# A change to a kernel

A Trainium2 kernel in Tile for eight cores. Each change is traced through the code before it is run; then its result is given, and at the end why.

## The inputs

From the reference program:

~~~python
kernel_name = 'mk_decoder_postln_d1_seqx_r4_a57417'
~~~

The reference program's inputs, by name, type and shape, before any split over the cores:

~~~text
x: bfloat16 [16, 256, 256]
ctx_1024: bfloat16 [16, 77, 256]
L0_attn_w_qkv: bfloat16 [768, 256]
L0_attn_w_out: bfloat16 [256, 256]
L0_attn_b_out: bfloat16 [256]
L0_xattn_Wq: bfloat16 [256, 256]
L0_xattn_bq: bfloat16 [256]
L0_xattn_Wk: bfloat16 [256, 256]
L0_xattn_bk: bfloat16 [256]
L0_xattn_Wv: bfloat16 [256, 256]
L0_xattn_bv: bfloat16 [256]
L0_ffn_ln1_weight: bfloat16 [256]
L0_ffn_ln1_bias: bfloat16 [256]
L0_ffn_ln2_weight: bfloat16 [256]
L0_ffn_ln2_bias: bfloat16 [256]
L0_ffn_qkv_weight: bfloat16 [384, 256]
L0_ffn_proj_weight: bfloat16 [256, 256]
L0_ffn_router_weight: bfloat16 [8, 256]
L0_ffn_moe_w1: bfloat16 [8, 256, 512]
L0_ffn_moe_w2: bfloat16 [8, 512, 256]
~~~

## The kernel

This version passes the check below. Parts that the changes do not touch are left out, as marked.

~~~python
# ... lines 1 to 4 stand in the diff
BF = mybir.dt.bfloat16
F32 = mybir.dt.float32
U32 = mybir.dt.uint32
AF = mybir.ActivationFunctionType
ALU = mybir.AluOpType
AX = mybir.AxisListType
EPS = 1e-5
ALL = [list(range(8))]
def input_shard_spec():
    b = ("core_a", "core_b", "hbm")
    return {"x": (b, None, None), "ctx_1024": (b, None, None)}
def _constants():
    p = np.arange(128)
    ident = np.eye(128)
    hmask = (p[:, None] // 16 == p[None, :] // 16).astype(np.float64)
    neg = np.zeros((128, 128))
    neg[:16, :] = np.where(p[:16, None] > (p % 16)[None, :], -1e30, 0.0)
    hot = np.zeros((128, 256))
    hot[:16, :] = np.arange(16)[:, None] == (np.arange(256)[None, :] % 16)
    cb = np.concatenate([hmask, neg, hot], 1).astype(ml_dtypes.bfloat16)
    eps = np.tile(np.array([[EPS, EPS * EPS, 1e-6, -1.0]]), (128, 1))
    iota = np.tile(np.arange(8)[None, :], (128, 1))
    cf = np.concatenate([eps, iota], 1).astype(np.float32)
    return ident.astype(ml_dtypes.bfloat16), cb, cf
def kernel(tc, ins, outs):
    nc = tc.nc
    out = outs[0]
    V, A, T, P, SP = nc.vector, nc.scalar, nc.tensor, nc.gpsimd, nc.sync
    id_np, cb_np, cf_np = _constants()
    id_d = nc.inline_tensor(id_np, name="id_tab")
    cb_d = nc.inline_tensor(cb_np, name="cb_tab")
    cf_d = nc.inline_tensor(cf_np, name="cf_tab")
    with (
        tc.sbuf_pool(name="sb", bufs=1) as sb,
        tc.sbuf_pool(name="wk", bufs=2) as wk,
# ... lines 40 to 48 stand in the diff
        def psB(name, shape, dt=F32):
            turn[0] += 1
            return (psY if turn[0] % 5 in (2, 4) else psH)(name, shape, dt)
        t_in = sb.tile
        ident_t = t_in([128, 128], BF, name="ident")
        x_sb = t_in([128, 2, 2, 256], BF, name="x_sb")
        wkv = t_in([128, 4, 256], BF, name="wkv")
        wqq = t_in([128, 2, 256], BF, name="wqq")
        cb = t_in([128, 512], BF, name="cb")
        cf = t_in([128, 12], F32, name="cf")
        ctx = t_in([77, 2, 256], BF, name="ctx")
        wq = t_in([128, 2, 256], BF, name="wq")
        wkk = t_in([128, 2, 256], BF, name="wkk")
        wv = t_in([128, 2, 256], BF, name="wv")
        wo = t_in([128, 2, 256], BF, name="wo")
        vec = t_in([10, 128], BF, name="vec")
        brow = t_in([1, 2, 256], BF, name="brow")
        wf = t_in([128, 3, 256], BF, name="wf")
        wp = t_in([128, 2, 256], BF, name="wp")
# ... lines 68 to 72 left out
        A.dma_start(out=ident_t[:], in_=id_d[:, :])
        SP.dma_start(out=x_sb[:, 0], in_=ins["x"][:, 0:128, :].rearrange("s p c -> p s c"))
        A.dma_start(out=wkv[:], in_=rows("L0_attn_w_qkv")[:, 2:6])
        SP.dma_start(out=x_sb[:, 1], in_=ins["x"][:, 128:256, :].rearrange("s p c -> p s c"))
        A.dma_start(out=wqq[:], in_=rows("L0_attn_w_qkv")[:, 0:2])
# ... lines 78 to 80 left out
        SP.dma_start(out=wkk[:], in_=rows("L0_xattn_Wk"))
        SP.dma_start(out=wq[:], in_=rows("L0_xattn_Wq"))
        SP.dma_start(out=ctx[:], in_=ins["ctx_1024"].rearrange("s k c -> k s c"))
        P.dma_start(out=brow[:, 0, :], in_=ins["L0_attn_b_out"].rearrange("(o c) -> o c", o=1))
        for i, k in enumerate(["L0_xattn_bq", "L0_ffn_ln1_weight", "L0_ffn_ln1_bias", "L0_ffn_ln2_weight", "L0_ffn_ln2_bias"]):
            P.dma_start(out=vec[2 * i:2 * i + 2, :], in_=ins[k].rearrange("(t p) -> t p", p=128))
        P.dma_start(out=brow[:, 1, :], in_=ins["L0_xattn_bv"].rearrange("(o c) -> o c", o=1))
        SP.dma_start(out=wv[:], in_=rows("L0_xattn_Wv"))
        SP.dma_start(out=wf[:], in_=rows("L0_ffn_qkv_weight"))
        SP.dma_start(out=wp[:], in_=rows("L0_ffn_proj_weight"))
# ... lines 91 to 110 left out
        P.memset(mhalf[:], -0.5)
        ebase = t_in([128, 8], F32, name="ebase")
        P.memset(ebase[:], float(np.e))
        identf_t = t_in([128, 128], F32, name="identf")
        P.tensor_copy(identf_t[:], ident)
        identf = identf_t[:]
        pw = psA("pw", [128, 256])
        for i in range(14):
            T.matmul(pw[:], wz[:, 0:128], wz[:], start=True, stop=True)
        Q = range(4)
        nr = [t_in([128, 256], BF, name=f"nr{q}") for q in Q]
        xr = [t_in([128, 256], F32, name=f"xr{q}") for q in Q]
        every = [t_in([128, 8, 256], BF, name=f"every{q}") for q in Q]
        zrow = t_in([1, 128], BF, name="zrow")
        P.memset(zrow[:], 0.0)
        ev = [0]
        def evac(o, i):
# ... lines 128 to 130 left out
            else:
                A.copy(o, i)
        with tc.collective(
            replica_groups=ALL,
            shared_outs=[t[:] for t in (*nr, *xr, *every)],
            sems=12,
        ) as cc:
            xT = t_in([128, 2, 512], BF, name="xT")
            for h in range(2):
                pt = psA("pt", [128, 2, 256], BF)
                for s in range(2):
                    for kt in range(2):
                        T.transpose(pt[:, kt, s * 128:(s + 1) * 128], x_sb[:, h, s, kt * 128:(kt + 1) * 128], ident)
                evac(xT[:, :, h * 256:(h + 1) * 256], pt[:])
            wkvT = t_in([128, 2, 512], BF, name="wkvT")
            for kt in range(2):
                pt = psB("ptw", [128, 512], BF)
                for o in range(4):
                    T.transpose(pt[:, o * 128:(o + 1) * 128], wkv[:, o, kt * 128:(kt + 1) * 128], ident)
                evac(wkvT[:, kt, :], pt[:])
            wqT = t_in([128, 2, 256], BF, name="wqT")
            pt = psB("ptw", [128, 2, 256], BF)
            for kt in range(2):
                for o in range(2):
                    T.transpose(pt[:, kt, o * 128:(o + 1) * 128], wqq[:, o, kt * 128:(kt + 1) * 128], ident)
            evac(wqT[:], pt[:])
            def elu1(dst, src):
                e = wk.tile([128, 512], BF, name="elu_e", tag="elu_e")
                A.activation(e[:], src, AF.Exp, bias=neg1)
                V.scalar_tensor_tensor(dst, e[:], 1.0, src, ALU.min, ALU.max)
# ... lines 161 to 163 left out
            for h in range(2):
                pk = psB("pk", [128, 512])
                T.matmul(pk[:], ones, onest[0:1, :], start=True, stop=False, skip_group_check=True)
                for s in range(2):
                    t = (2 * h + s) * 128
                    for kt in range(2):
                        T.matmul(pk[:, s * 256:(s + 1) * 256], xT[:, kt, t:t + 128], wkvT[:, kt, 0:256], start=False, stop=kt == 1, skip_group_check=True)
                elu1(k_sb[h][:].rearrange("p s c -> p (s c)"), pk[:])
            for h in range(2):
                pvv = psA("pvv", [128, 2, 256])
# ... lines 174 to 178 left out
            for hh in range(2):
                pq = psB("pq", [128, 512])
                T.matmul(pq[:], ones, onest[0:1, :], start=True, stop=False)
                for kt in range(2):
                    T.matmul(pq[:], wqT[:, kt, hh * 128:(hh + 1) * 128], xT[:, kt, :], start=False, stop=kt == 1)
                elu1(qT[:, hh, :], pq[:])
            pks = psA("pks", [128, 4, 128])
            pkv = psA("pkv", [128, 4, 128])
            for dst, rhs in ((pks, None), (pkv, v_sb)):
                for s in range(2):
                    for hh in range(2):
                        c = slice(hh * 128, (hh + 1) * 128)
                        for h in range(2):
                            r = onest[:, 0:128] if rhs is None else rhs[h][:, s, c]
# ... lines 193 to 195 left out
            V.tensor_tensor(ksm[:], pks[:], hmask.unsqueeze(1).to_broadcast([128, 4, 128]), ALU.mult)
            V.tensor_tensor(kvm[:], pkv[:], hmask.unsqueeze(1).to_broadcast([128, 4, 128]), ALU.mult)
            woT = t_in([128, 2, 256], BF, name="woT")
            wvT = t_in([128, 2, 256], BF, name="wvT")
            def transposed(src, dst):
                pt = psB("ptw", [128, 2, 256], BF)
                for kt in range(2):
                    for o in range(2):
                        T.transpose(pt[:, kt, o * 128:(o + 1) * 128], src[:, o, kt * 128:(kt + 1) * 128], ident)
                evac(dst[:], pt[:])
            transposed(wo, woT)
            ctxT = t_in([128, 2, 154], BF, name="ctxT")
            pt = psB("ptw", [128, 2, 2, 78], BF)
            for kt in range(2):
                for s in range(2):
                    T.transpose(pt[:, kt, s, 0:77], ctx[:, s, kt * 128:(kt + 1) * 128], ident[0:77, 0:77])
            evac(ctxT[:].rearrange("p a (s k) -> p a s k", s=2), pt[:, :, :, 0:77])
            vT = t_in([128, 10], F32, name="vT")
            vTb = t_in([128, 10], BF, name="vTb")
            pt = psB("ptw", [128, 10], BF)
            T.transpose(pt[:], vec[:, :], ident[0:10, 0:10])
            V.tensor_copy(vTb[:], pt[:])
            V.tensor_copy(vT[:], pt[:])
            mth = t_in([128, 2, 256], BF, name="mth")
            mtl = t_in([128, 2, 256], BF, name="mtl")
            pm = psB("pm", [128, 2, 256])
            for ct in range(2):
                for d in range(2):
# ... lines 224 to 258 stand in the diff
                mv = wk.tile([128, n, 2], F32, name="mv" + nm, tag="mv", bufs=6)
                for i, src in enumerate(srcs):
# ... lines 261 to 266 stand in the diff
            vh = t_in([77, 2, 256], BF, name="vh")
# ... lines 268 to 411 stand in the diff
            wpT = t_in([64, 4, 256], BF, name="wpT")
# ... lines 413 to 429 stand in the diff
                            pt[:, 0:256].rearrange("p (j ih i d) -> p ih i j d", j=4, ih=2, i=2)[:, ih],
                            AF.Copy, scale=0.25,
# ... lines 432 to 459 stand in the diff
            def pow_rstd(mv, nm):
                ve = wk.tile([128, 1], F32, name="ve" + nm, tag="ve" + nm)
                r = wk.tile([128, 1], F32, name="r" + nm, tag="r" + nm)
                V.tensor_scalar(ve[:], mv[:, 0, 1:2], EPS, None, ALU.add)
                P.tensor_tensor(r[:], ve[:], mhalf[:, 0:1], ALU.pow)
                return r
            def act_rstd(mv, nm):
                r = wk.tile([128, 1], F32, name="r" + nm, tag="r" + nm)
# ... lines 468 to 653 stand in the diff
                r = pow_rstd(mv, "4")
                V.tensor_scalar(fo[:], acc[q][:], mv[:, 0, 0:1], r[:], ALU.subtract, ALU.mult)
                sem = cc.sems[8 + q]
                cc.remote_dma_broadcast_einops(every[q][:], fo[:], remote_sem=sem, repeat="R p c -> S p R c")
                cc.wait_inc(sem, 16, acquire=[every[q][:]])
# ... lines 659 to 695 stand in the diff
~~~

## The check

Each version is built for the chip and then run in the instruction-level simulator with its race detector on. The run must end, and the outputs must be finite and agree with the reference within bounds. A version can fail by a data race, a semaphore race, a deadlock, NaN or inf, wrong values, a read of memory that it has not written, or a refusal by the build. The simulator fills memory that was never written with NaN and refuses most reads of bytes that still belong to an earlier tile. Tile gives a tile its slot at its first write; tiles of one tag take their slots in the order in which the code first writes them, while other ready work may be reordered; a deadlock over slots is found when the kernel is built.

## Change 1, to the kernel above

~~~diff
--- before.py
+++ after.py
@@ -1,4 +1,3 @@
-import heapq
 import numpy as np
 import ml_dtypes
 from concourse import mybir, bass
@@ -40,9 +39,9 @@
         tc.psum_pool(name="ps", bufs=1) as pp,
     ):
         def psA(name, shape, dt=F32):
-            return pp.tile(shape, dt, tag="A", bufs=3, name=name)
+            return pp.tile(shape, dt, tag="A", bufs=4, name=name)
         def psH(name, shape, dt=F32):
-            return pp.tile(shape, dt, tag="H", bufs=3, name=name)
+            return pp.tile(shape, dt, tag="H", bufs=2, name=name)
         def psY(name, shape, dt=F32):
             return pp.tile(shape, dt, tag="Y", bufs=2, name=name)
         turn = [0]
@@ -224,35 +223,47 @@
                     T.matmul(pm[:, ct, :], wkk[:, d, ct * 128:(ct + 1) * 128], wq[:, d, :], start=d == 0, stop=d == 1)
             A.copy(mth[:], pm[:])
             V.tensor_tensor(mtl[:], pm[:], mth[:], ALU.subtract)
-            puv = psB("puv", [128, 2])
-            for ct in range(2):
-                for d in range(2):
-                    T.matmul(puv[:, ct:ct + 1], wkk[:, d, ct * 128:(ct + 1) * 128], vTb[:, d:d + 1], start=d == 0, stop=d == 1)
             vvh = t_in([128, 2], BF, name="vvh")
             vvl = t_in([128, 2], BF, name="vvl")
-            V.tensor_copy(vvh[:], puv[:])
-            V.tensor_tensor(vvl[:], puv[:], vvh[:], ALU.subtract)
             gh = t_in([128, 2, 154], BF, name="gh")
             gl = t_in([128, 2, 154], BF, name="gl")
-            pg = psB("pg", [128, 2, 154])
-            for ct in range(2):
-                n = 0
-                for w in (mth, mtl):
-                    for c2 in range(2):
-                        T.matmul(pg[:, ct, :], w[:, c2, ct * 128:(ct + 1) * 128], ctxT[:, c2, :], start=n == 0, stop=n == 3)
-                        n += 1
-            A.copy(gh[:], pg[:])
-            V.tensor_tensor(gl[:], pg[:], gh[:], ALU.subtract)
-            pr = psB("pr", [1, 154])
-            n = 0
-            for w in (vvh, vvl):
-                for c2 in range(2):
-                    T.matmul(pr[:], w[:, c2:c2 + 1], ctxT[:, c2, :], start=n == 0, stop=n == 3)
-                    n += 1
             vrh = t_in([1, 154], BF, name="vrh")
             vrl = t_in([1, 154], BF, name="vrl")
-            V.tensor_copy(vrh[:], pr[:])
-            V.tensor_tensor(vrl[:], pr[:], vrh[:], ALU.subtract)
+            held_banks, outs_held = [0], [0]
+            def psC(name, shape, dt=F32):
+                held_banks[0] += 1
+                return psA(name, shape, dt)
+            def release(n=1):
+                held_banks[0] -= n
+            def key_prep():
+                yield "P", 1.15, 0.17
+                puv = psB("puv", [128, 2])
+                for ct in range(2):
+                    for d in range(2):
+                        T.matmul(puv[:, ct:ct + 1], wkk[:, d, ct * 128:(ct + 1) * 128], vTb[:, d:d + 1], start=d == 0, stop=d == 1)
+                pg = psB("pg", [128, 2, 154])
+                for ct in range(2):
+                    n = 0
+                    for w in (mth, mtl):
+                        for c2 in range(2):
+                            T.matmul(pg[:, ct, :], w[:, c2, ct * 128:(ct + 1) * 128], ctxT[:, c2, :], start=n == 0, stop=n == 3)
+                            n += 1
+                yield "A", 0.31, 0.17
+                A.copy(gh[:], pg[:])
+                yield "D", 0.6, 0.17
+                V.tensor_copy(vvh[:], puv[:])
+                V.tensor_tensor(gl[:], pg[:], gh[:], ALU.subtract)
+                V.tensor_tensor(vvl[:], puv[:], vvh[:], ALU.subtract)
+                yield "P", 0.5, 0.17
+                pr = psB("pr", [1, 154])
+                n = 0
+                for w in (vvh, vvl):
+                    for c2 in range(2):
+                        T.matmul(pr[:], w[:, c2:c2 + 1], ctxT[:, c2, :], start=n == 0, stop=n == 3)
+                        n += 1
+                yield "D", 0.55, 0.17
+                V.tensor_copy(vrh[:], pr[:])
+                V.tensor_tensor(vrl[:], pr[:], vrh[:], ALU.subtract)
             def moments(srcs, nm):
                 n = len(srcs)
                 st = wk.tile([128, n, 6], F32, name="st" + nm, tag="st", bufs=4)
@@ -261,6 +272,14 @@
                     V.bn_stats(st[:, i, :], src)
                     V.bn_aggr(mv[:, i, :], st[:, i, :])
                 return mv
+            def stats(src, nm):
+                st = wk.tile([128, 6], F32, name="st" + nm, tag="st", bufs=4)
+                mv = wk.tile([128, 1, 2], F32, name="mv" + nm, tag="mv", bufs=6)
+                yield "D", 0.34, 0.13
+                V.bn_stats(st[:], src)
+                yield "D", 0.08, 0.16
+                V.bn_aggr(mv[:, 0, :], st[:])
+                return mv
             x2f = t_in([128, 4, 256], F32, name="x2f")
             ns = [t_in([128, 256], BF, name=f"ns{q}") for q in Q]
             xs = [t_in([128, 256], F32, name=f"xs{q}") for q in Q]
@@ -268,144 +287,156 @@
             vl = t_in([77, 2, 256], BF, name="vl")
             vf = t_in([77, 2, 256], F32, name="vf")
             def value_prep():
+                yield "P", 0.43, 0.17
                 pt = psY("ptw", [128, 2, 256], BF)
                 for kt in range(2):
                     for o in range(2):
                         T.transpose(pt[:, kt, o * 128:(o + 1) * 128], wv[:, o, kt * 128:(kt + 1) * 128], ident)
-                yield 0.6
+                yield "A", 0.48, 0.17
                 A.copy(wvT[:], pt[:])
-                yield 0.7
                 pv = psY("pv", [77, 2, 256])
                 for s in range(2):
+                    yield "P", 0.6, 0.0
                     for c2 in range(2):
                         T.matmul(pv[:, s, :], ctxT[:, c2, s * 77:(s + 1) * 77], wvT[:, c2, :], start=c2 == 0, stop=False)
                     T.matmul(pv[:, s, :], onest[0:1, 0:77], brow[:, 1, :], start=False, stop=True)
-                yield 1.3
+                yield "A", 0.48, 0.17
                 A.copy(vf[:], pv[:])
                 P.tensor_copy(vh[:], vf[:])
                 P.tensor_tensor(vl[:], vf[:], vh[:], ALU.subtract)
-                yield 1.0
             def send(dst, src, sem):
                 cc.remote_dma_broadcast_einops(dst[:], src[:], remote_sem=sem, rearrange="R (u S) c -> S (R u) c")
                 cc.wait_inc(sem, 16, acquire=[dst[:]])
             oT = [t_in([128, 2, 128], BF, name=f"oT{q}") for q in Q]
             def linear(q, ps):
                 h, o = q // 2, q % 2 * 64
+                yield "P", 0.3, 0.17
                 pdn = ps("pdn", [128, 2, 2, 2, 64])
                 for i, m in enumerate((ksm, kvm)):
                     for hh in range(2):
                         for s in range(2):
                             t = (2 * h + s) * 128 + o
                             T.matmul(pdn[:, i, hh, s, :], m[:, 2 * s + hh, :], qT[:, hh, t:t + 64], start=True, stop=True)
-                yield 0.4
+                yield "A", 0.8, 0.16
                 z = wk.tile([128, 256], F32, name="z", tag="z")
                 A.activation(z[:], pdn[:, 0].rearrange("p a s t -> p (a s t)"), AF.Ln, bias=eps6)
                 A.activation(z[:], z[:], AF.Exp, scale=-1.0)
-                yield 0.85
+                yield "D", 0.34, 0.17
                 V.tensor_tensor(oT[q][:].rearrange("p a t -> p (a t)"), pdn[:, 1].rearrange("p a s t -> p (a s t)"), z[:], ALU.mult)
-                yield 0.5
-            def stage2(q, ps):
+            def stage2(q):
                 h, o = q // 2, q % 2 * 64
                 late = q >= 2
-                py = ps("py", [128, 256])
+                yield "P", 0.65, (0.0 if q else 1.2), 1
+                py = psC("py", [128, 256])
                 T.matmul(py[:], ones, brow[:, 0, :], start=True, stop=False, skip_group_check=True)
                 for s in range(2):
                     T.matmul(py[64 * s:64 * s + 64, :], ident[:, o:o + 64], x_sb[:, h, s, :], start=False, stop=False, skip_group_check=True)
+                yield "P", 0.43, 0.19
                 for hh in range(2):
                     T.matmul(py[:], oT[q][:, hh, :], woT[:, hh, :], start=False, stop=hh == 1, skip_group_check=True)
-                yield 0.6
                 yy = py
                 if late:
+                    yield "A", 0.27, 0.17
                     yy = wk.tile([128, 256], F32, name="yf", tag="yf")
                     A.copy(yy[:], py[:])
-                    yield 0.6
-                mv = moments([yy[:]], "1")
-                yield 0.6
+                    release()
+                mv = yield from stats(yy[:], "1")
                 r = wk.tile([128, 1], F32, name="r1", tag="r1", bufs=4)
                 if late:
+                    yield "G", 2.0, 0.17
                     ve = wk.tile([128, 1], F32, name="ve1", tag="ve1")
                     P.tensor_scalar(ve[:], mv[:, 0, 1:2], EPS, None, ALU.add)
                     P.tensor_tensor(r[:], ve[:], mhalf[:, 0:1], ALU.pow)
                     P.tensor_scalar(x2f[:, q, :], yy[:], mv[:, 0, 0:1], r[:], ALU.subtract, ALU.mult)
-                    yield 2.4
                 else:
+                    yield "A", 0.43, 0.15
                     A.activation(r[:], mv[:, 0, 1:2], AF.Ln, bias=eps1)
                     A.activation(r[:], r[:], AF.Exp, scale=-0.5)
-                    yield 0.5
+                    yield "D", 0.45, 0.13
                     V.tensor_scalar(x2f[:, q, :], py[:], mv[:, 0, 0:1], r[:], ALU.subtract, ALU.mult)
-                    yield 0.6
-                px = ps("px", [128, 2, 128])
+                    release()
+                yield "P", 0.43, 0.19, 1
+                px = psC("px", [128, 2, 128])
                 for kt in range(2):
                     T.transpose(px[:, kt, :], x2f[:, q, kt * 128:(kt + 1) * 128], identf)
-                yield 0.6
+                yield "A", 0.27, 0.14
                 xh = wk.tile([128, 2, 128], BF, name="xh", tag="xh")
                 xl = wk.tile([128, 2, 128], BF, name="xl", tag="xl")
                 A.copy(xh[:], px[:])
-                yield 0.4
+                yield "D", 0.34, -0.34
                 V.tensor_tensor(xl[:], px[:], xh[:], ALU.subtract)
-                pc = ps("pc", [128, 80])
+                release()
+                yield "P", 0.75, 0.0, 1
+                pc = psC("pc", [128, 80])
                 T.matmul(pc[:, 0:77], zrow[:], onest[0:1, 0:77], start=True, stop=False, skip_group_check=True)
                 for s in range(2):
                     for w in (vrh, vrl):
                         T.matmul(pc[64 * s:64 * s + 64, 0:77], ones[:, 0:64], w[:, s * 77:(s + 1) * 77], start=False, stop=False, skip_group_check=True)
                 for a, g in ((xh, gh), (xh, gl), (xl, gh)):
+                    if a is xl:
+                        yield "P", 0.26, 0.19
                     for s in range(2):
                         for kt in range(2):
                             T.matmul(pc[64 * s:64 * s + 64, 0:77], a[:, kt, 64 * s:64 * s + 64], g[:, kt, s * 77:(s + 1) * 77], start=False, stop=a is xl and kt == 1, skip_group_check=True)
-                yield 0.9
+                yield "D", 0.14, 0.15
                 nmx = wk.tile([128, 1], F32, name="nmx", tag="nmx")
                 V.tensor_reduce(nmx[:], pc[:, 0:77], AX.X, ALU.max, negate=True)
-                yield 0.3
                 pe = wk.tile([128, 77], BF, name="pe", tag="pe")
                 sm = wk.tile([128, 1], F32, name="sm", tag="sm")
                 if late:
                     tf = wk.tile([128, 77], F32, name="tf", tag="tf")
                     P.tensor_scalar(nmx[:], nmx[:], -0.5, None, ALU.mult)
+                    yield "A", 0.5, 0.6
                     A.activation(tf[:], pc[:, 0:77], AF.Tanh, bias=nmx[:], scale=-0.5)
                     P.tensor_scalar(tf[:], tf[:], 1.0, None, ALU.add)
-                    yield 1.2
+                    release()
+                    yield "D", 0.55, 0.13
                     V.reciprocal(tf[:], tf[:])
+                    yield "D", 0.3, 0.15
                     V.tensor_scalar(pe[:], tf[:], -0.5, None, ALU.add)
                     V.tensor_reduce(sm[:], tf[:], AX.X, ALU.add)
-                    V.tensor_scalar(sm[:], sm[:], -38.5, None, ALU.add)
-                    yield 1.1
                 else:
+                    yield "A", 0.31, 0.15
                     A.activation(pe[:], pc[:, 0:77], AF.Exp, bias=nmx[:], accum_out=sm[:])
-                    yield 0.45
-                rs = wk.tile([128, 1], F32, name="rsm", tag="rsm")
-                V.reciprocal(rs[:], sm[:])
-                ppt = ps("ppt", [77, 128], BF)
+                    release()
+                yield "P", 0.11, 0.19, 1
+                ppt = psC("ppt", [77, 128], BF)
                 T.transpose(ppt[:], pe[:], ident)
-                yield 0.25
+                yield "D", 0.13, 0.13
                 pT = wk.tile([77, 128], BF, name="pT", tag="pT")
                 V.tensor_copy(pT[:], ppt[:])
-                yield 0.25
-                po = ps("po", [128, 256])
+                release()
+                yield "P", 0.5, 0.19, 1
+                po = psC("po", [128, 256])
                 for s in range(2):
                     T.matmul(po[64 * s:64 * s + 64, :], pT[:, 64 * s:64 * s + 64], vh[:, s, :], start=True, stop=False, skip_group_check=True)
                     T.matmul(po[64 * s:64 * s + 64, :], pT[:, 64 * s:64 * s + 64], vl[:, s, :], start=False, stop=True, skip_group_check=True)
-                yield 0.65
+                yield "D", 0.4, 0.13
+                rs = wk.tile([128, 1], F32, name="rsm", tag="rsm")
+                if late:
+                    V.tensor_scalar(sm[:], sm[:], -38.5, None, ALU.add)
+                V.reciprocal(rs[:], sm[:])
                 y2 = wk.tile([128, 256], F32, name="y2", tag="y2")
                 V.scalar_tensor_tensor(y2[:], po[:], rs[:], x2f[:, q, :], ALU.mult, ALU.add)
-                mv = moments([y2[:]], "2")
-                yield 0.9
+                release()
+                mv = yield from stats(y2[:], "2")
                 r = wk.tile([128, 2], F32, name="r2", tag="r2", bufs=4)
                 if late:
+                    yield "G", 1.0, 0.17
                     ve = wk.tile([128, 2], F32, name="ve2", tag="ve2")
                     P.tensor_scalar(ve[:, 1:2], mv[:, 0, 1:2], 1.0 + EPS, EPS * EPS, ALU.mult, ALU.add)
                     P.tensor_scalar(ve[:, 0:1], mv[:, 0, 1:2], EPS, None, ALU.add)
                     P.tensor_tensor(r[:], ve[:], mhalf[:, 0:2], ALU.pow)
-                    yield 1.2
                 else:
+                    yield "A", 0.62, 0.15
                     A.activation(r[:, 1:2], mv[:, 0, 1:2], AF.Ln, bias=eps2, scale=1.0 + EPS)
                     A.activation(r[:, 0:1], mv[:, 0, 1:2], AF.Ln, bias=eps1)
                     A.activation(r[:], r[:], AF.Exp, scale=-0.5)
-                    yield 0.7
+                yield "D", 0.33, 1.75
                 V.tensor_scalar(ns[q][:], y2[:], mv[:, 0, 0:1], r[:, 1:2], ALU.subtract, ALU.mult)
                 send(nr[q], ns[q], cc.sems[2 * q])
                 P.tensor_scalar(xs[q][:], y2[:], mv[:, 0, 0:1], r[:, 0:1], ALU.subtract, ALU.mult)
                 send(xr[q], xs[q], cc.sems[2 * q + 1])
-                yield 1.9
             wqf = t_in([128, 2, 256], BF, name="wqf")
             wkvp = t_in([128, 2, 576], BF, name="wkvp")
             wpp = t_in([128, 2, 256], BF, name="wpp")
@@ -413,17 +444,19 @@
             wrT = t_in([128, 2, 8], F32, name="wrT")
             wrw = t_in([128, 2, 8], F32, name="wrw")
             brb = t_in([1, 8], F32, name="brb")
+            brt = t_in([128, 8], F32, name="brt")
             onesf = t_in([1, 128], F32, name="onesf")
             P.memset(onesf[:], 1.0)
+            P.memset(wkvp[:], 0.0)
+            for o in range(2):
+                P.tensor_copy(wpp[:, o, :].rearrange("p (i j d) -> p j i d", i=4, j=4), wp[:, o, :].rearrange("p (j i d) -> p j i d", j=4, i=4))
             def third_prep():
-                P.memset(wkvp[:], 0.0)
-                for o in range(2):
-                    P.tensor_copy(wpp[:, o, :].rearrange("p (i j d) -> p j i d", i=4, j=4), wp[:, o, :].rearrange("p (j i d) -> p j i d", j=4, i=4))
-                for kt in range(2):
+                for kt in range(2):
+                    yield "P", 0.33, 0.17
                     pt = psY("ptw", [128, 384], BF)
                     for o in range(3):
                         T.transpose(pt[:, o * 128:(o + 1) * 128], wf[:, o, kt * 128:(kt + 1) * 128], ident)
-                    yield 0.5
+                    yield "A", 0.5, 0.0
                     for ih in range(2):
                         A.activation(
                             wqf[:, kt, ih * 128:(ih + 1) * 128].rearrange("p (i j d) -> p i j d", i=2, j=4),
@@ -432,28 +465,33 @@
                         )
                     diag = wkvp[:, kt, :].rearrange("p (j x) -> p j x", x=144)[:, :, 0:128].rearrange("p j (a y) -> p j a y", a=2)[:, :, :, 0:16]
                     A.copy(diag, pt[:, 256:384].rearrange("p (a j d) -> p j a d", a=2, j=4))
-                    yield 0.9
                 pt = psY("ptw", [64, 4, 256], BF)
                 for i in range(4):
+                    yield "P", 0.22, (0.17 if i == 3 else 0.0)
                     for o in range(2):
                         T.transpose(pt[:, i, o * 128:(o + 1) * 128], wpp[:, o, i * 64:(i + 1) * 64], ident)
-                yield 1.0
-                A.copy(wpT[:], pt[:])
-                yield 1.2
+                for u in range(2):
+                    yield "A", 0.48, 0.0
+                    A.copy(wpT[:, 2 * u:2 * u + 2], pt[:, 2 * u:2 * u + 2])
+                yield "P", 0.2, 0.17
                 pt = psY("ptw", [128, 2, 8], BF)
                 for kt in range(2):
                     T.transpose(pt[:, kt, :], wr[:, kt * 128:(kt + 1) * 128], ident[0:8, 0:8])
-                yield 0.4
+                yield "A", 0.1, 1.0
                 A.copy(wrT[:], pt[:])
                 for kt in range(2):
                     P.tensor_scalar(wrw[:, kt, :], wrT[:, kt, :], vT[:, 6 + kt:7 + kt], None, ALU.mult)
-                yield 0.6
+                yield "P", 0.3, 0.2
                 pt = psY("pbr", [1, 8])
                 for kt in range(2):
                     T.matmul(pt[:], vT[:, 8 + kt:9 + kt], wrT[:, kt, :], start=kt == 0, stop=kt == 1)
-                yield 0.4
+                yield "A", 0.1, 0.17
                 A.copy(brb[:], pt[:])
-                yield 0.4
+                yield "P", 0.3, 0.2
+                pt = psY("pbt", [128, 8])
+                T.matmul(pt[:], onesf[:], brb[:], start=True, stop=True)
+                yield "A", 0.1, 0.17
+                A.copy(brt[:], pt[:])
             l2T = [t_in([128, 2, 128], BF, name=f"l2T{q}") for q in Q]
             acc = [t_in([128, 256], F32, name=f"acc{q}") for q in Q]
             gw = [t_in([128, 8], F32, name=f"gw{q}") for q in Q]
@@ -468,186 +506,228 @@
                 A.activation(r[:], mv[:, 0, 1:2], AF.Ln, bias=eps1)
                 A.activation(r[:], r[:], AF.Exp, scale=-0.5)
                 return r
-            def attn(q, p1, early):
+            def attn(q, early):
                 lead = q == 0
+                yield "P", 0.22, 0.17, 2
                 tT = wk.tile([128, 2, 128], BF, name="tT", tag="tT")
-                pts = [p1("pnt", [128, 128], BF) for kt in range(2)]
+                pts = [psC("pnt", [128, 128], BF) for kt in range(2)]
                 for kt in range(2):
                     T.transpose(pts[kt][:], nr[q][:, kt * 128:(kt + 1) * 128], ident)
-                yield 0.45
                 for kt in range(2):
                     o = tT[:, kt, :].rearrange("p (b s) -> p s b", b=8)
                     i = pts[kt][:].rearrange("p (s b) -> p s b", b=8)
                     w, b = vT[:, 2 + kt:3 + kt], vT[:, 4 + kt:5 + kt]
                     if kt or not lead:
+                        yield "A", 0.35, (0.17 if kt else 0.0)
                         A.activation(o, i, AF.Identity, bias=b, scale=w)
                     else:
+                        yield "D", 0.33, -0.33
                         V.tensor_scalar(o, i, w, b, ALU.mult, ALU.add)
-                yield 0.5 if lead else 0.85
-                pq = p1("pq3", [128, 2, 128])
+                release(2)
+                yield "P", 0.43, 0.0, (3 if lead else 2)
+                pq = psC("pq3", [128, 2, 128])
                 for ih in range(2):
                     for kt in range(2):
                         T.matmul(pq[:, ih, :], wqf[:, kt, ih * 128:(ih + 1) * 128], tT[:, kt, :], start=kt == 0, stop=kt == 1)
-                pk = [p1("pk3", [128, 2, 128]) for u in range(2)]
+                yield "P", 0.86, -0.7
+                pk = [psC("pk3", [128, 2, 128] if lead else [128, 4, 128]) for u in range(2 if lead else 1)]
+                pkj = [pk[j // 2][:, j % 2, :] if lead else pk[0][:, j, :] for j in range(4)]
                 for j in range(4):
                     for kt in range(2):
-                        T.matmul(pk[j // 2][:, j % 2, :], wkvp[:, kt, j * 128:(j + 1) * 128], tT[:, kt, :], start=kt == 0, stop=kt == 1)
-                yield 0.55
+                        T.matmul(pkj[j], wkvp[:, kt, j * 128:(j + 1) * 128], tT[:, kt, :], start=kt == 0, stop=kt == 1)
+                yield "A", 0.53, -0.25
                 q3 = wk.tile([64, 8, 2, 2, 16], BF, name="q3", tag="q3")
                 for il in range(2):
                     A.copy(q3[:, :, :, il, :].rearrange("p b a s -> p a b s"), pq[64 * il:64 * il + 64].rearrange("p a (b s) -> p a b s", b=8))
-                yield 0.45
                 kv = wk.tile([128, 8, 4, 16], BF, name="kv", tag="kv")
-                for u in range(2):
-                    o, i = kv[:, :, 2 * u:2 * u + 2, :].rearrange("p b j t -> p j b t"), pk[u][:].rearrange("p j (b t) -> p j b t", b=8)
-                    if u and not lead:
-                        A.copy(o, i)
-                    else:
-                        V.tensor_copy(o, i)
-                yield 0.8
-                pS = p1("pS", [128, 256])
+                if lead:
+                    for u in range(2):
+                        yield "D", 0.34, (0.17 if u else 0.1)
+                        V.tensor_copy(kv[:, :, 2 * u:2 * u + 2, :].rearrange("p b j t -> p j b t"), pk[u][:].rearrange("p j (b t) -> p j b t", b=8))
+                else:
+                    yield "A", 0.48, 0.19
+                    A.copy(kv[:].rearrange("p b j t -> p j b t"), pk[0][:].rearrange("p j (b t) -> p j b t", b=8))
+                release(3 if lead else 2)
+                yield "P", 0.64, 0.0, 2
+                pS = psC("pS", [128, 256])
                 T.matmul(pS[:], negm, hot, start=True, stop=False, skip_group_check=True)
                 for b in range(8):
                     lhs = q3[:, b].rearrange("p a l s -> p (a l s)")
                     pb = 64 * (b // 2 % 2)
                     cg = 64 * (b // 4 * 2 + b % 2)
                     T.matmul(pS[pb:pb + 64, cg:cg + 64], lhs, kv[0:64, b].rearrange("p j t -> p (j t)"), start=False, stop=True, skip_group_check=True)
-                pV = p1("pV", [128, 4, 64], BF)
+                yield "P", 0.33, -0.14
+                pV = psC("pV", [128, 4, 64], BF)
                 for g in range(4):
                     T.transpose(pV[:, g, :], kv[64:128, 2 * g:2 * g + 2].rearrange("p b j t -> p (b j t)"), ident[64:128, 64:128])
-                yield 0.65
+                yield "D", 0.34, 0.13
                 S3 = pS[:].rearrange("p (g t) -> p g t", t=16)
                 mx = wk.tile([128, 16], F32, name="mx", tag="mx")
                 V.tensor_reduce(mx[:], S3, AX.X, ALU.max)
+                yield "D", 0.34, 0.13
                 sd = wk.tile([128, 256], F32, name="sd", tag="sd")
                 V.tensor_tensor(sd[:].rearrange("p (g t) -> p g t", t=16), S3, mx[:].unsqueeze(2).to_broadcast([128, 16, 16]), ALU.subtract)
-                yield 0.3
-                vb = wk.tile([128, 4, 64], BF, name="vb", tag="vb")
-                A.copy(vb[:], pV[:])
-                yield 0.6
+                release()
                 ssum = wk.tile([128, 16], F32, name="ssum", tag="ssum")
                 pb3 = wk.tile([128, 256], BF, name="pb3", tag="pb3")
                 pb3v = pb3[:].rearrange("p (g t) -> p g t", t=16)
+                vb = wk.tile([128, 4, 64], BF, name="vb", tag="vb")
+                yield "A", 0.31, 0.0
                 if early:
                     se = wk.tile([128, 256], BF, name="se", tag="se")
                     se3 = se[:].rearrange("p (g t) -> p g t", t=16)
                     A.activation(se[:], sd[:], AF.Exp)
-                    yield 0.45
-                    V.tensor_reduce(ssum[:], se3, AX.X, ALU.add)
-                    V.reciprocal(ssum[:], ssum[:])
-                    V.tensor_tensor(pb3v, se3, ssum[:].unsqueeze(2).to_broadcast([128, 16, 16]), ALU.mult)
-                    yield 1.1
                 else:
                     sf = wk.tile([128, 256], F32, name="sf", tag="sf")
                     sf3 = sf[:].rearrange("p (g t) -> p g t", t=16)
                     A.activation(sf[:], sd[:], AF.Tanh, scale=-0.5)
                     P.tensor_scalar(sf[:], sf[:], 1.0, None, ALU.add)
-                    yield 1.4
-                    V.reciprocal(sf[:], sf[:])
-                    yield 1.8
+                yield "A", 0.27, (-0.12 if early else 0.7)
+                A.copy(vb[:], pV[:])
+                release()
+                if early:
+                    yield "D", 0.34, 0.1
+                    V.tensor_reduce(ssum[:], se3, AX.X, ALU.add)
+                    yield "D", 0.17, 0.1
+                    V.reciprocal(ssum[:], ssum[:])
+                    yield "D", 0.34, 0.13
+                    V.tensor_tensor(pb3v, se3, ssum[:].unsqueeze(2).to_broadcast([128, 16, 16]), ALU.mult)
+                else:
+                    for u in range(4):
+                        yield "D", 0.45, 0.0
+                        c = slice(u * 64, u * 64 + 64)
+                        V.reciprocal(sf[:, c], sf[:, c])
+                    yield "D", 0.34, 0.1
                     V.tensor_reduce(ssum[:], sf3, AX.X, ALU.add)
+                    yield "D", 0.3, 0.1
                     V.tensor_scalar(ssum[:], ssum[:], -8.0, None, ALU.add)
                     V.reciprocal(ssum[:], ssum[:])
+                    yield "D", 0.34, 0.13
                     V.scalar_tensor_tensor(pb3v, sf3, -0.5, ssum[:].unsqueeze(2).to_broadcast([128, 16, 16]), ALU.add, ALU.mult)
-                    yield 1.2
-                pP = p1("pP", [128, 256], BF)
+                yield "P", 0.22, 0.19, 1
+                pP = psC("pP", [128, 256], BF)
                 for u in range(2):
                     T.transpose(pP[:, u * 128:(u + 1) * 128], pb3[:, u * 128:(u + 1) * 128], ident)
-                yield 0.35
                 pT3 = wk.tile([128, 256], BF, name="pT3", tag="pT3")
                 if lead:
+                    yield "D", 0.2, 0.13
                     V.tensor_copy(pT3[:], pP[:])
                 else:
+                    yield "A", 0.27, 0.15
                     A.copy(pT3[:], pP[:])
-                yield 0.35
+                release()
+                yield "P", 0.25, 0.19, 2
                 aT = wk.tile([64, 4, 16, 8], BF, name="aT", tag="aT")
-                pOs = [p1("pO", [64, 4, 64]) for r in range(2)]
+                pOs = [psC("pO", [64, 4, 64]) for r in range(2)]
                 for g in range(4):
                     for r in range(2):
                         rr = slice(64 * r, 64 * r + 64)
                         T.matmul(pOs[r][:, g, :], vb[rr, g, :], pT3[rr, g * 64:(g + 1) * 64], start=True, stop=True)
-                yield 0.4
                 for r in range(2):
                     src = pOs[r][:].rearrange("p g (i s) -> p i s g", i=4)
                     dst = aT[:].rearrange("p i s (g r) -> p r i s g", r=2)[:, r]
                     if r or not lead:
+                        yield "A", 0.27, (0.2 if r else 0.0)
                         A.copy(dst, src)
                     else:
+                        yield "D", 0.34, -0.34
                         V.tensor_copy(dst, src)
-                yield 0.5
-                pf = p1("pf", [128, 256])
+                release(2)
+                yield "P", 0.43, 0.19, 1
+                pf = psC("pf", [128, 256])
                 for i in range(4):
                     T.matmul(pf[:], aT[:, i].rearrange("p s b -> p (s b)"), wpT[:, i, :], start=i == 0, stop=i == 3)
-                yield 0.6
+                yield "D", 0.34, 0.13
                 hid = wk.tile([128, 256], F32, name="hid", tag="hid", bufs=3)
                 V.tensor_tensor(hid[:], pf[:], xr[q][:], ALU.add)
-                mv = moments([hid[:]], "3")
-                yield 0.85
-                r3 = act_rstd(mv, "3") if lead else pow_rstd(mv, "3")
-                P.tensor_tensor(acc[q][:], hid[:], xr[q][:], ALU.add)
-                yield 0.5 if lead else 0.8
+                release()
+                mv = yield from stats(hid[:], "3")
                 n2 = wk.tile([128, 256], F32, name="n2", tag="n2")
                 if lead:
+                    yield "A", 0.43, 0.15
+                    r3 = act_rstd(mv, "3")
                     A.preload_act_table_set("gelu_apprx_tanh_and_others")
+                    yield "D", 0.33, 0.13
                     V.tensor_scalar(n2[:], hid[:], mv[:, 0, 0:1], r3[:], ALU.subtract, ALU.mult)
+                    P.tensor_tensor(acc[q][:], hid[:], xr[q][:], ALU.add)
                 else:
+                    yield "G", 2.0, 0.17
+                    r3 = pow_rstd(mv, "3")
                     P.tensor_scalar(n2[:], hid[:], mv[:, 0, 0:1], r3[:], ALU.subtract, ALU.mult)
-                yield 0.45 if lead else 1.4
-                pl = [p1("pl", [128, 128]) for kt in range(2)]
-                for kt in range(2):
+                    P.tensor_tensor(acc[q][:], hid[:], xr[q][:], ALU.add)
+                pl = []
+                for kt in range(2):
+                    yield "P", 0.22, (0.0 if kt == 0 else -0.05), (0 if kt else 2)
+                    if not kt:
+                        pl += [psC("pl", [128, 128]) for u in range(2)]
                     T.transpose(pl[kt][:], n2[:, kt * 128:(kt + 1) * 128], identf)
-                yield 0.5
                 l2f = wk.tile([128, 2, 128], F32, name="l2f", tag="l2f")
                 for kt in range(2):
+                    yield "D", 0.32, (0.15 if kt else 0.0)
                     V.tensor_scalar(l2T[q][:, kt, :], pl[kt][:], vT[:, 6 + kt:7 + kt], vT[:, 8 + kt:9 + kt], ALU.mult, ALU.add)
+                open_experts(q)
                 for kt in range(2):
                     if lead:
+                        yield "D", 0.2, (0.13 if kt else 0.0)
                         V.tensor_copy(l2f[:, kt, :], pl[kt][:])
                     else:
+                        yield "A", 0.2, (0.17 if kt else 0.0)
                         A.copy(l2f[:, kt, :], pl[kt][:])
-                yield 0.5
-                pr = p1("prr", [128, 8])
-                T.matmul(pr[:], onesf[:], brb[:], start=True, stop=False)
-                for kt in range(2):
-                    T.matmul(pr[:], l2f[:, kt, :], wrw[:, kt, :], start=False, stop=kt == 1)
-                yield 0.3
+                release(2)
+                yield "P", 0.9, 0.19, 1
+                pr = psC("prr", [128, 8])
+                for kt in range(2):
+                    T.matmul(pr[:], l2f[:, kt, :], wrw[:, kt, :], start=kt == 0, stop=kt == 1)
+                yield "D", 0.7, 0.15
                 lg = wk.tile([128, 8], F32, name="lg", tag="lg")
-                V.tensor_copy(lg[:], pr[:])
+                V.tensor_tensor(lg[:], pr[:], brt[:], ALU.add)
+                release()
                 m8 = wk.tile([128, 8], F32, name="m8", tag="m8")
                 i8 = wk.tile([128, 8], U32, name="i8", tag="i8")
                 V.max_with_indices(m8[:], i8[:], lg[:])
                 ge = wk.tile([128, 8], F32, name="ge", tag="ge")
                 gd = wk.tile([128, 8], F32, name="gd", tag="gd")
                 gs = wk.tile([128, 1], F32, name="gs", tag="gs")
+                f2 = wk.tile([128, 2], F32, name="f2", tag="f2")
+                g1 = wk.tile([128, 8], F32, name="g1", tag="g1")
                 V.tensor_scalar(ge[:], m8[:], m8[:, 0:1], None, ALU.subtract)
+                V.tensor_copy(f2[:], i8[:, 0:2])
+                yield "A", 0.11, 0.15
                 A.activation(ge[:], ge[:], AF.Tanh, scale=0.5)
-                yield 0.9
+                yield "D", 0.6, 0.1
                 V.tensor_scalar(gd[:], ge[:], -1.0, 1.0, ALU.mult, ALU.add)
                 V.reciprocal(gd[:], gd[:])
                 V.scalar_tensor_tensor(ge[:], ge[:], 1.0, gd[:], ALU.add, ALU.mult)
+                yield "D", 0.45, 0.1
                 V.tensor_reduce(gs[:], ge[:], AX.X, ALU.add)
                 V.reciprocal(gs[:], gs[:])
-                f2 = wk.tile([128, 2], F32, name="f2", tag="f2")
-                V.tensor_copy(f2[:], i8[:, 0:2])
+                yield "D", 0.8, 0.1
                 V.tensor_scalar(ge[:, 0:2], ge[:, 0:2], gs[:], None, ALU.mult)
-                g1 = wk.tile([128, 8], F32, name="g1", tag="g1")
                 V.tensor_scalar(g1[:], iota8, f2[:, 0:1], ge[:, 0:1], ALU.is_equal, ALU.mult)
                 V.tensor_scalar(gw[q][:], iota8, f2[:, 1:2], ge[:, 1:2], ALU.is_equal, ALU.mult)
                 V.tensor_tensor(gw[q][:], gw[q][:], g1[:], ALU.add)
-                yield 2.0
-            def moe_up(q, e):
+                weighed(q)
+            def expert(q, e):
+                yield "P", 0.55, 0.19
                 ph = psH("ph", [128, 4, 128])
                 for ft in range(4):
                     for kt in range(2):
                         T.matmul(ph[:, ft, :], w1[:, e, kt, ft * 128:(ft + 1) * 128], l2T[q][:, kt, :], start=kt == 0, stop=kt == 1)
+                yield "A", 0.5, 0.15
                 hs = wk.tile([128, 4, 128], BF, name="hs", tag="hs", bufs=7)
                 A.activation(hs[:], ph[:], AF.Gelu_apprx_tanh)
-                return hs
-            def moe_down(q, e, hs):
+                next_up()
+                yield "W", q, e
+                yield "P", 0.53, 0.19, 0, 1
+                outs_held[0] += 1
                 py = psY("pyy", [128, 256])
                 for ft in range(4):
                     T.matmul(py[:], hs[:, ft, :], w2[:, e, ft, :], start=ft == 0, stop=ft == 3)
+                yield "D", 0.4, 0.1
                 V.scalar_tensor_tensor(acc[q][:], py[:], gw[q][:, e:e + 1], acc[q][:], ALU.mult, ALU.add)
+                outs_held[0] -= 1
+                if e == 7:
+                    finish(q)
             def finish(q):
                 fo = t_in([128, 256], BF, name=f"fo{q}")
                 mv = moments([acc[q][:]], "4")
@@ -659,37 +739,67 @@
                 dst = out.rearrange("l (q b r) c -> q l b (r c)", q=4, r=8)[q]
                 SP.dma_start(out=dst, in_=every[q][:].rearrange("p r c -> p (r c)"))
             def chain(q):
-                yield from stage2(q, (psA, psH, psY, psA)[q])
-                yield from attn(q, psH if q == 1 else psA, q < 2)
+                yield from stage2(q)
+                yield from attn(q, q < 2)
+            clock = {"P": 0.0, "A": 0.0, "D": 0.0, "G": 0.0}
+            ready, held, weights_at, todo = [], {q: [] for q in Q}, {}, []
+            now, order, ups = [0.0], [0], [2]
+            moe = [False]
+            def push(gen, rank, t):
+                req = next(gen, None)
+                if req is None:
+                    return
+                if req[0] == "W":
+                    if req[1] not in weights_at:
+                        held[req[1]].append((gen, rank, t))
+                        return
+                    req = next(gen)
+                    t = max(t, weights_at[q_of[id(gen)]] - 0.7)
+                order[0] += 1
+                ready.append((gen, rank, t, req, order[0]))
+            q_of = {}
+            def open_experts(q):
+                moe[0] = True
+                for e in range(8):
+                    g = expert(q, e)
+                    q_of[id(g)] = q
+                    todo.append((g, 4 + 0.01 * (8 * q + e)))
+                while ups[0] and todo:
+                    ups[0] -= 1
+                    g, rank = todo.pop(0)
+                    push(g, rank, now[0])
+            def next_up():
+                ups[0] += 1
+                while ups[0] and todo:
+                    ups[0] -= 1
+                    g, rank = todo.pop(0)
+                    push(g, rank, now[0])
+            def weighed(q):
+                weights_at[q] = now[0]
+                for gen, rank, t in held[q]:
+                    req = next(gen)
+                    order[0] += 1
+                    ready.append((gen, rank, max(t, now[0] - 0.7), req, order[0]))
+            def run():
+                while ready:
+                    free = 4 - held_banks[0]
+                    able = [i for i in range(len(ready)) if sum(ready[i][3][3:4]) <= free and sum(ready[i][3][4:]) <= 2 - outs_held[0]]
+                    k = min(able, key=lambda i: (max(ready[i][2], clock[ready[i][3][0]]) + 0.15 * ready[i][1], ready[i][4]))
+                    gen, rank, t, req, _ = ready.pop(k)
+                    eng, dur, lat = req[:3]
+                    if eng == "P" and moe[0]:
+                        dur *= 0.6 if rank < 4 else 1.0
+                    t = max(t, clock[eng])
+                    clock[eng] = t + dur
+                    now[0] = t + dur + lat
+                    push(gen, rank, now[0])
+            for q, t in zip(Q, (0.0, 2.4, 4.0, 5.0)):
+                push(linear(q, psH), (0, 1, 2, 2)[q], t)
+            push(key_prep(), 0.5, 0.0)
+            push(value_prep(), 0.6, 1.0)
+            push(third_prep(), 1.5, 5.0)
+            for q, t in zip(Q, (0.35, 4.3, 11.0, 20.0)):
+                push(chain(q), q, t)
             E = mybir.EngineType
-            units = [(q, e) for q in Q for e in range(8)]
-            live = {}
-            def expert(n):
-                live[n] = moe_up(*units[n])
-                yield 4.4
-                moe_down(*units[n], live.pop(n))
-                if units[n][1] == 7:
-                    finish(units[n][0])
-            heap, count = [], [0]
-            def plan(t, gen):
-                count[0] += 1
-                heapq.heappush(heap, (t, count[0], gen))
-            def run(until):
-                while heap and heap[0][0] < until:
-                    t, key, gen = heapq.heappop(heap)
-                    d = next(gen, None)
-                    if d is not None:
-                        plan(t + d, gen)
-            T1 = 22.0
-            for q, t in zip(Q, (0.0, 3.4, 4.8, 5.8)):
-                plan(t, linear(q, psH if q % 2 else psA))
-            for q, t in zip(Q, (1.75, 5.3, 11.0, 20.0)):
-                plan(t, chain(q))
-            plan(2.0, value_prep())
-            plan(6.5, third_prep())
-            for n in range(32):
-                plan(T1 + 1.25 * n + 0.05, expert(n))
             with tc.manual_schedule(engines={E.PE, E.Activation, E.DVE}):
-                run(T1)
-            with tc.manual_schedule(engines={E.PE}):
-                run(1e9)
+                run()
~~~

### Trace

1. Hunks in order.
 - `heapq` import dropped.
 - PSUM tags: A 3→4 banks, H 3→2, Y stays 2.
 - puv/pg/pr move into `key_prep()`. New `psC`, `release`, `held_banks`, `outs_held`.
 - `stats` is a generator form of `moments`.
 - Yields now carry engine, duration, latency and bank needs. `stage2` and `attn` draw on A through `psC`; all linears draw on H.
 - In `third_prep`, the wkvp memset and wpp copies move earlier. New `brt` comes from a Y bank `pbt`, and `prr` loses its bias matmul.
 - Non-lead `pk3` becomes one [128,4,128] tile. The late reciprocal is cut into four.
 - `moe_up`/`moe_down` become `expert`. `run()` orders emission, and PE, Activation and DVE are all under one `manual_schedule`.

2. Space. The tags sum to 4+2+2 = 8 banks, which is all the Trainium skill's PSUM page gives per partition. `pk3` at [128,4,128] F32 is 2048 bytes, exactly one bank. Its four j groups each use `start=kt == 0` in the same bank. Each group ends at kt=1 before the next starts, so a later start clears bits only where no partial sum is open. `brt` adds 32 bytes a partition.

3. New names. `brt` is written by `A.copy(brt[:], pt[:])` and read by `V.tensor_tensor(lg[:], pr[:], brt[:], ALU.add)`: one PSUM and one SBUF input, legal for DVE. The bias was a ones-row matmul inside `prr`; now `onesf` times `brb` gives the same rows, and `prr` starts with `start=kt == 0`. The sum is unchanged. `wkvp` zeros still precede `diag` in program order. `sm` with -38.5 is still corrected before `V.reciprocal(rs[:], sm[:])`.

4. Can a consumer be emitted before its producer, now that order comes from `run()`? Trips, by key `max(t, clock)+0.15*rank`:
 - Linear 0 P at 0; chain 0 `py` at 0.35; linear 0 A at 0.47; key_prep P at 1.0.
 - Linear 0 D at 1.43 writes oT0. Chain 0's second P, which reads oT0, comes at 2.2.
 - Linear 1 D is at 4.67, chain 1's `py` near 6.1.
 - key_prep's last D is near 5.5, while chain 0's `pc` matmul, reading vrh and gh, is near 6.75.
 - value_prep ends near 5.7, before `po` near 9.3.
 - Linear 2 D is near 11.8, chain 2's oT read near 13.6. Linear 3 ends near 13.3, and chain 3 starts at 20.
 - third_prep's wqf is written by about 10.6 and read near 15.7. wpT is written near 13.7 and read near 23.6. brt comes near 19, `prr` after 25.

 Each producer is emitted first.

5. H and Y are not counted outside the experts. Can a third tile be written while two have readers emitted later? The visible `psB` calls before key_prep number 11, so puv gets turn 12 (Y), pg 13 (H), pr 14 (Y), if the left-out lines add none. H: pdn0 and pg, then pdn0 is read; pdn1 and pg, then both are read; pdn2 and pdn3. Never three. Y: puv and the value transpose, then pv and pr, then third_prep alone, whose `ptw` is read before its next write. Never three. One shift of `turn` moves a tile between tags, but the overlap stays short.

6. Experts. `ups` starts at 2 and `next_up()` runs after the Gelu is emitted, so at most two `ph` are unread. `pyy` asks for index 4 of its request and `outs_held` caps it at 2. `hs` has 7 slots and no counter. Could an eighth Gelu precede the first `pyy`? A slot of `ups` turns over in about 0.55+0.19+0.5+0.15 = 1.39, so the eighth Gelu starts about 5.5 after `open_experts(0)`. `weighed(0)` comes after about 4.5, and held generators then get `now - 0.7`, ahead of newer ups. That leaves six or seven live. Narrow, but the count holds at that point.

7. Bank A. `able` needs `sum(...) <= free`, with `free = 4 - held_banks[0]`. A steps ask for what they take except two: `"P", 0.86, -0.7` for `pk3` and `"P", 0.33, -0.14` for `pV`. Their banks are asked for one step earlier (3 or 2, then 2). Another chain can slip in between. Five held would make `free` -1, so even a zero request is refused and `min` over an empty list fails the build.

8. Lead first. After pq3 at 15.69 the clock is 16.12, and rank 0 has the lowest possible PE key, so `pk3` follows with no PE step between. The same holds for pS and pV. Held is 3, then 2.

9. Chain 1, near 21.4: held are px of chain 2 and py of chain 3, so 2. `pq3` asks 2 and is popped; held 3, clock 21.61. Chain 0 then wants `pO` with need 2, but free is 1, so it is refused. `pk3` at key 21.76 takes the fourth. px is released near 22.0 and `kv` releases two near 22.6, so chain 0 gets its two. Chain 1's pS near 24.2 goes in at held 2, and pV follows at 4, with chain 0 in its `hid` stage and asking for none.

10. Chains 2 and 3. One way for chain 2 to overflow: chain 3 holds one and chain 1 takes two (`pO` or `pl`) inside the gap after chain 2's `pq3`. At about 34 chain 1 is near `pl`/`prr`. The estimate does not place it in that gap, and cannot rule it out either. Nothing shows an overflow.

11. Could a legal count still deadlock? While held stays at 4 or less, each A tile written finds a slot whose readers were emitted earlier. The waits for A slots then point backward in emission order, and they alone close no cycle. The uncounted H and Y tiles meet the same condition by step 5.

12. Generator re-entry. `next_up()` runs inside one expert and advances only others taken from `todo`. `weighed` advances only held ones. `q_of` ids belong to live generators and are overwritten on reuse. Every holder's next request needs no bank until it releases, so `able` is not empty while counts are right.

13. wk tags with two slots. `sm` now lives until `y2`. Chain 0 frees it near 10, chain 1 near 14.8, and chain 2 writes after 24, so two suffice. `vb`, `kv` and `q3` are shared by adjacent chains only.

14. Weighing. Data paths are preserved and semaphores are untouched. The riskiest access is chain 1's `pk3` write into the fourth A bank, closed by `sum(ready[i][3][3:4]) <= free`, which refused chain 0's `pO`. The residual risk is an overflow of bank A late in the schedule, or of `hs`, either ending at build time. The forecast is a pass.

Verdict before the run: it passes the check (chance of passing: 72 in 100).

### Result

The version passed the check.

## Why change 1 passed

A near version deadlocked:

~~~text
concourse.bass_interp.DeadlockException: Deadlock detected!
Tile pyy_969 (needed by I-970, InstMatmult from kernel.py::724) is waiting for a slot of tag 'Y' of pool 'ps' (bufs=2); all of that tag's slots are held by pyy_950, pyy_962.
If the tiles on a line above must be live at the same time, raise bufs= for their tag or give some of them another tag.
Core 0, ins I-971, InstMatmult from kernel.py::724 deadlocked waiting for instruction I-970, InstMatmult from kernel.py::724 to start in instruction I-971
Core 0, ins I-972, InstMatmult from kernel.py::724 deadlocked waiting for instruction I-971, InstMatmult from kernel.py::724 to start in instruction I-972
[cut]
~~~

From that version to this one:

~~~diff
--- before.py
+++ after.py
@@ -230,5 +230,5 @@
             vrh = t_in([1, 154], BF, name="vrh")
             vrl = t_in([1, 154], BF, name="vrl")
-            held_banks = [0]
+            held_banks, outs_held = [0], [0]
             def psC(name, shape, dt=F32):
                 held_banks[0] += 1
@@ -719,5 +719,6 @@
                 next_up()
                 yield "W", q, e
-                yield "P", 0.53, 0.19
+                yield "P", 0.53, 0.19, 0, 1
+                outs_held[0] += 1
                 py = psY("pyy", [128, 256])
                 for ft in range(4):
@@ -725,4 +726,5 @@
                 yield "D", 0.4, 0.1
                 V.scalar_tensor_tensor(acc[q][:], py[:], gw[q][:, e:e + 1], acc[q][:], ALU.mult, ALU.add)
+                outs_held[0] -= 1
                 if e == 7:
                     finish(q)
@@ -782,5 +784,5 @@
                 while ready:
                     free = 4 - held_banks[0]
-                    able = [i for i in range(len(ready)) if sum(ready[i][3][3:]) <= free]
+                    able = [i for i in range(len(ready)) if sum(ready[i][3][3:4]) <= free and sum(ready[i][3][4:]) <= 2 - outs_held[0]]
                     k = min(able, key=lambda i: (max(ready[i][2], clock[ready[i][3][0]]) + 0.15 * ready[i][1], ready[i][4]))
                     gen, rank, t, req, _ = ready.pop(k)
~~~

The tightest place is tag `Y`, which has `bufs=2`. PE and DVE follow emission order under `manual_schedule`. When `weighed(q)` runs, several held experts enter `ready` together, each about to write a `pyy` and read it later with `V.scalar_tensor_tensor(acc[q][:], py[:], ...)`.

`run()` ranks by estimated time plus `0.15 * ready[i][1]`, and neither term counts unread `Y` tiles. If its DVE clock runs late, it can pick a third `pyy` matmul before either reader of the first two is emitted.

The near version allowed this: its expert request was `"P", 0.53, 0.19`, and `able` compared `sum(ready[i][3][3:])` with bank A alone. The message shows the result: `pyy_969` waits for a slot while `pyy_950` and `pyy_962` hold both, and I-971 and I-972 wait behind I-970. The printed part of the message does not name what blocks the two readers. Likely they stand on DVE behind work that needs PE instructions after I-970.

The passing version requests `0, 1`, counts `outs_held` up at the write and down after the read is emitted, and tests `sum(ready[i][3][4:]) <= 2 - outs_held[0]`. A third write is therefore emitted only after an earlier tile's reader. The rule comes from the code and the message: an in-order engine must not meet more unread tiles than the tag has slots while their readers stand behind work that needs its later instructions.

On a chip. No chip run of this version is shown, and a pass in the simulator leaves that open.

The trace in hindsight. The forecast was right. Step 6 decided it: "`outs_held` caps it at 2" is exactly what the near version lacked, though step 14 ranked the `pk3` write in bank A as riskier.

The recounted figures hold: 11 visible `psB` calls, turns 12 to 14 as Y, H, Y, 2048 bytes for `pk3`, and 4.67 for linear 1's D.

Step 5 rested on left-out lines adding no `psB` call. The `hs` count in step 6 and the late overlaps in steps 9, 10 and 13 were estimates. The pass settles that bank A's count never went above four at a pick, since `min` over an empty list would have failed, and that `hs` caused no deadlock on this emitted order; it does not show how many `hs` tiles were live.

To carry over. Where a generator scheduler fixes the order of PE and DVE, check for each PSUM tag that a count in the picker, a token such as `ups` or the traced emission order keeps the tiles whose reader is not yet emitted within `bufs`; estimated times alone do not bound that number.
